# A change to a kernel

A Trainium2 kernel in raw Bass. Each change is traced through the code before it is run; then its result is given, and at the end why.

## The inputs

The reference program's inputs, by name, type and shape:

~~~text
x: float32 [6250, 256]
src: int32 [106250]
dst: int32 [106250]
L0_gnn_W_layer: float32 [256, 256]
L0_gnn_b_layer: float32 [256]
L0_gnn_w_a1: float32 [1, 256]
L0_gnn_b_a1: float32 [1]
L0_gnn_w_a2: float32 [1, 256]
L0_gnn_b_a2: float32 [1]
L0_mix_W_qkv: float32 [256, 768]
L0_mix_b_qkv: float32 [768]
L0_mix_W_out: float32 [256, 256]
L0_mix_b_out: float32 [256]
L0_ffn_router_w: float32 [8, 256]
L0_ffn_w1: float32 [8, 682, 256]
L0_ffn_w2: float32 [8, 256, 682]
L0_ffn_w3: float32 [8, 682, 256]
~~~

## The kernel

This version passes the check below. Parts that the changes do not touch are left out, as marked.

~~~python
from contextlib import ExitStack
import concourse.bass as bass
from concourse import mybir
ALU = mybir.AluOpType
ACT = mybir.ActivationFunctionType
AX = mybir.AxisListType
F32 = mybir.dt.float32
I32 = mybir.dt.int32
BF16 = mybir.dt.bfloat16
P = 128
N = 6250
C = 256
E = 106250
NT = 49
LAST = N - 48 * P
NB = 7
SW = NB * P
HEAD = 6 * P * P
ROWS6 = (E - HEAD) // P
REST6 = E - HEAD - ROWS6 * P
PAD0 = 64
NBK = 49
LAST_KEY = 63 * 256 + 127
KEY_BASE = 1 << 14
GT = 880
G = 4
NG = GT // G
RING = 8
XR = 10
TW = C + 2
DUMMY = NT * P
F = 682
FH = F // 2
FC = 6
FL = F - 5 * P
NE = 8
LATE = 2
MT = 105
REGION = 50 * P
RB = 7
SLOPE = 0.01
EPS = 1e-5
def build(nc, x, src, dst, w_h, w_hT, b_h, w_a, b_a, w_qkv, w_vT, b_qkv, w_out, b_out, b_cols, w_router, w13, w2, out):
    assert (E + NBK * 127) // P <= GT <= SW and ROWS6 < PAD0 and (2 * N + NE * 127) // P <= MT
    ctx = ExitStack()
    with ctx:
        def sem(name):
            return ctx.enter_context(nc.semaphore(name))
        psum_all = ctx.enter_context(nc.psum_tensor("psum", [P, 8 * 512], F32))
        def dram(name, shape, dt):
            return nc.dram_tensor(name, shape, dt).ap()
        table_d = dram("table", [DUMMY + 1, TW], F32)
        mix_d = dram("mix_inputs", [NT, P, 2 * C], F32)
        q2t_d, base_d = mix_d[:, :, 0:C], mix_d[:, :, C:2 * C]
        xs_d = dram("expert_in", [NE * REGION + P, TW], F32)
        ACC_W, W2_W, W13_W = NT * TW, NE * FC * C, NE * 2 * 2 * F
        R1, R2, R3, R4 = 0, ACC_W, ACC_W + W2_W, ACC_W + W2_W + W13_W
        arena = ctx.enter_context(nc.sbuf_tensor("arena", [P, 52900], F32))
        at = {1: R1, 2: R2, 3: R3, 4: R4}
        ends = {1: R3, 2: R3, 3: R4, 4: 52900}
        def take(region, width, dt=F32, parts=P):
            a = at[region]
            at[region] += width
            assert at[region] <= ends[region], (region, dict(at))
            v = arena[0:parts, a:a + width]
            return v if dt == F32 else v.bitcast(dt)
        def restart(region):
            at[region] = {1: R1, 2: R2, 3: R3, 4: R4}[region]
        w13_sb = arena[:, R3:R4]
        ident, ones, before, iota = take(4, P), take(4, P), take(4, P), take(4, P)
# ... lines 71 to 107 left out
        bweight = take(1, 1)
        at[2] = at[1]
        QK, VO, H0, ONE, A0 = 0, 2 * C, 3 * C, 4 * C, 4 * C + 1
        WW, HW = 4 * C + 3, C + 3
# ... lines 112 to 114 left out
        wvt_sb, wout_sb = take(2, 2 * C), take(2, 2 * C)
        bias = take(2, WW)
        bias_parts = take(2, H0 // 2, BF16)
        ones_b = take(2, P // 2, BF16)
        at_p = at[2]
        psum = [psum_all[:, i * 512:(i + 1) * 512] for i in range(8)]
        s = {}
        again = {}
        for j in range(8):
            again[f"mix_in{j}"] = (f"x_in{j}", 80)
        again["xs_in0"], again["router_in"] = ("x_in8", 80), ("x_in9", 16 * len(range(9, NT, XR)))
        for j in range(3):
            n = len(range(j, NT, 3))
            again[f"x2_out{j}"] = (f"h_out{j}", 16 * n)
            again[f"x2_out{j + 3}"] = (f"base_out{j}", 16 * n)
        again["x2_out6"], again["x2_out7"] = ("q2t_out0", 16 * len(range(0, NT, 3))), ("q2t_out1", 16 * len(range(1, NT, 3)))
        again["xs_in1"] = ("q2t_out2", 16 * len(range(2, NT, 3)))
        again["w2_in"], again["tails_in"] = ("weights_in", 16 * 11), ("edges_in", 96)
        for new, old_ in (("y_done", "h_done"), ("yo_ready", "h_taken"), ("gate_done", "qk_done"), ("mid_done", "vo_done"),
                          ("xs_turned", "q2_turned"), ("xst_ready", "q2t_ready"), ("up_done", "xn_turned"),
                          ("logits_done", "kn_ready"), ("xn2t_ready", "xnt_ready"), ("x2_ready", "base_ready")):
            again[new] = (old_, NT)
        def after(name, value):
            return value + again[name][1]
        def S(name):
            name = again.get(name, (name, 0))[0]
            if name not in s:
                s[name] = sem(name)
            return s[name]
        def due(value):
            return not isinstance(value, int) or value > 0
        class Order:
            def __init__(self, eng, name):
                self.eng, self.name, self.n = eng, name, 0
            def __call__(self, ins):
                self.n += 1
                ins.then_inc(S(self.name), 1)
                return ins
        def phase(eng, k):
            eng.drain().then_inc(S("stage_done"), 1)
            eng.wait_ge(S("stage_done"), 5 * k)
        wc = wcat.rearrange("p (k n) -> p k n", k=2)
        x_in = [take(2, C) for _ in range(XR)]
# ... lines 158 to 177 left out
        sums = take(2, NT + 1)
        fac = take(4, NT)
        kw_sb = take(4, 2 * C)
        a1_rows = take(2, P)
        a1t_at = at[4]
        a1t, same = take(4, GT), take(4, GT)
        bt_i = take(4, GT, I32)
        tile_f, tile_i = same, bt_i
        restart(2)
        acc = arena[:, R1:R1 + ACC_W]
        col_all = take(2, GT, I32)
        lane_all = take(2, GT, I32)
        lane_row = take(2, GT // 2, BF16)
        iota_b = take(2, P // 2, BF16)
        at[5], ends[5] = R3 + (NE - LATE) * 4 * F, R4
        rows_in = [take(2, G * TW) for _ in range(RING - 2)] + [take(5, G * TW) for _ in range(2)]
        hot = [take(5, G * P // 2, BF16) for _ in range(RING)]
        masked = [take(2, G * P) for _ in range(2)]
        member = [take(2, G * P) for _ in range(2)]
        weight = [take(2, G * P), take(5, G * P)]
        a2s = [take(2, G) for _ in range(2)]
        tile_max = take(2, G)
        nb = [take(2, G) for _ in range(2)]
        lin = take(2, G)
        lb = [take(2, 2 * G + 1) for _ in range(2)]
        dm0, dm = take(2, G), take(2, G)
        alpha = [take(2, G) for _ in range(RING)]
        score, leaky, zarg = take(2, G), take(2, G), take(2, G)
        wexp = [take(2, G) for _ in range(2)]
        at_gather = at[2]
        at[4] = a1t_at
        restart(2)
        MR = 8
        mix_in = [arena[:, R3 - 2 * C * (j + 1):R3 - 2 * C * j] for j in range(MR)]
        mix_q, mix_b = [m[:, 0:C] for m in mix_in], [m[:, C:2 * C] for m in mix_in]
        xn2t = [arena[:, R3 - 2 * C * MR - C * (j + 1):R3 - 2 * C * MR - C * j] for j in range(2)]
        W2_EARLY = (R3 - 2 * C * (MR + 1) - R2) // (FC * C)
        AHEAD = (R3 - at_gather) // (2 * C)
        rden = take(4, NT)
        st2 = [take(4, 6) for _ in range(2)]
        mv2 = take(4, 2 * NT)
        std2, rstd2, shift2 = take(4, NT), take(4, NT), take(4, NT)
        eps2 = take(4, 1)
        gate2 = take(4, NT)
        nidx, origin = take(4, NE), take(4, NE)
        restarts = take(4, NE * 2 * RB)
        top = take(4, 2 * RB)
# ... lines 225 to 236 left out
        restart(1)
        xs = [take(1, TW) for _ in range(2)]
        slot_gate = [take(1, 1) for _ in range(2)]
        unused = take(1, 1)
# ... lines 241 to 245 left out
        PW = 11 * P
# ... lines 247 to 252 left out
        def ds(i, n=1):
            return slice(i, i + n) if isinstance(i, int) else bass.ds(i, n)
        def tile_of(t, j):
            return t[j] if isinstance(j, int) else t[bass.ds(j, 1), :, :].rearrange("a p c -> (a p) c")
# ... lines 257 to 262 left out
        def halves(ap, d, h):
            return ap.rearrange("p (g h d) -> p g h d", h=2, d=d)[:, :, h, :]
        PIECES, BATCH = 5, 5
        SLOTS = PIECES * NT + 7
        LANE, GAP, EARLY = 10, 6, 2
        class Slots:
            def __init__(self, emit):
                self.emit, self.n = emit, 0
            def __call__(self, count):
                for _ in range(min(count, SLOTS - self.n)):
                    self.emit(self.n)
                    self.n += 1
        def tile_at(slot, lag):
            i, r = divmod(slot - lag, PIECES)
            return i if r == 0 and 0 <= i < NT else None
        def batch_at(slot, lag):
            b, r = divmod(slot - lag, PIECES * BATCH)
            return b if r == 0 and 0 < b < -(-NT // BATCH) else None
        def k_steps(tiles):
            return 2 * tiles + max(0, tiles - N // P)
        def first_sync(sp):
# ... lines 284 to 290 left out
            def ld(dst_, src_):
                sp.dma_start(dst_, src_).then_inc(S("weights_in"), 16)
            rows = "(k p) n -> p k n"
            x_tiles = x.rearrange("(t p) c -> t p c", p=P)
            def load_x(i):
                sp.dma_start(x_in[i % XR][:, :], x_tiles[i]).then_inc(S(f"x_in{i % XR}"), 16)
            for i in range(BATCH):
                load_x(i)
# ... lines 299 to 311 left out
            sp.wait_ge(S("zeros_ready"), 1)
            sp.dma_start(table_d[DUMMY:DUMMY + 1, :], zeros[0:1, 0:TW]).then_inc(S("cleared"), 16)
            sp.dma_start(out[NT * P:, :], zeros[:, 0:C]).then_inc(S("cleared"), 16)
            table_tiles = table_d[0:NT * P, :].rearrange("(t p) c -> t p c", p=P)
            sp.dma_start(xs_d[NE * REGION:NE * REGION + P, :], zeros[:, 0:TW]).then_inc(S("cleared"), 16)
            for i in range(NT):
                sp.wait_ge(S("h_taken"), i + 1)
                sp.dma_start(table_tiles[i], hb[i % 3][:, 0:TW]).then_inc(S(f"h_out{i % 3}"), 16)
                sp.wait_ge(S("base_ready"), i + 1)
                sp.dma_start(base_d[i], base[i % 3]).then_inc(S(f"base_out{i % 3}"), 16)
                if i + XR < NT:
                    load_x(i + XR)
# ... lines 324 to 334 left out
        def first_pool(pool):
# ... lines 336 to 352 left out
            pool.memset(wc[:, 1, ONE:ONE + 1], 0.0)
            pool.memset(bias[:, ONE:ONE + 1], 1.0).then_inc(S("pool_filled"), 1)
            pool.iota(tile_i[:, :], pattern=[[1, GT]], base=0, channel_multiplier=0)
            pool.iota(token_i[:, :], pattern=[[P, NT]], base=1, channel_multiplier=1)
# ... lines 357 to 436 left out
            def turn_all(to, of, sem):
                for b in range(NB):
                    last = nc.tensor.transpose(to[:, b * P:(b + 1) * P], of[:, b * P:(b + 1) * P], ident[:, :])
                    if b in (3, NB - 1):
                        last.then_inc(S(sem), 1)
# ... lines 442 to 462 left out
        def first_scalar(act):
            a = nc.scalar.activation
            def bucket(b):
                if b > 4:
                    act.wait_ge(S("hist_ready"), b - 4)
                a(sign_out[b % 4], row_f[:, :], ACT.Sign, bias=bound[:, b:b + 1], accum_out=above[:, b:b + 1])\
                    .then_inc(S("hist_ready"), 1)
            def deviations(b):
                t = slice(b * BATCH, min(NT, (b + 1) * BATCH))
                act.wait_ge(S("stats_done"), t.stop)
                var = mean_var.rearrange("p (t c) -> p t c", c=2)[:, t, 1]
                a(std[:, t], var, ACT.Sqrt, bias=eps[:, :]).then_inc(S("std_ready"), 1)
            def piece(s):
                b = batch_at(s, -9)
# ... lines 477 to 537 left out
            for k in range(8, 18):
                D = 1 << (k - 8)
                R = turn_r[0]
# ... lines 541 to 561 left out
                T = turn_t[0]
# ... lines 563 to 569 left out
        def first_vector(dve, o):
            v = nc.vector
            def stats(i):
                dve.wait_ge(S(f"x_in{i % XR}"), 16 * (i // XR) + 16)
                if i > 0:
                    dve.wait_ge(S("stats_done"), i)
                v.bn_stats(st6[i % 2][:, :], x_in[i % XR][:, :]).then_inc(S("ln_steps"), 1)
                dve.wait_ge(S("ln_steps"), i + 1)
                v.bn_aggr(mean_var[:, 2 * i:2 * i + 2], st6[i % 2][:, :]).then_inc(S("stats_done"), 1)
            def norms(b):
                dve.wait_ge(S("std_ready"), b + 1)
                t = slice(b * BATCH, min(NT, (b + 1) * BATCH))
                v.reciprocal(rstd[:, t], std[:, t]).then_inc(S("norms_ready"), 1)
                dve.wait_ge(S("norms_ready"), 2 * b + 1)
                v.scalar_tensor_tensor(shift_x[:, t], mean_var.rearrange("p (t c) -> p t c", c=2)[:, t, 0], -1.0, rstd[:, t],
                                       ALU.mult, ALU.mult).then_inc(S("norms_ready"), 1)
# ... lines 586 to 624 left out
            def piece(s):
                i = tile_at(s, 5)
                if i is not None:
# ... lines 628 to 630 left out
                    if i > 2:
                        dve.wait_ge(S(f"h_out{i % 3}"), 16 * (i // 3))
                        dve.wait_ge(S("a12_ready"), i - 2)
                    v.tensor_tensor(hb[i % 3][:, :], h_ps[:, 0:HW], bias[:, H0:H0 + HW], ALU.add).then_inc(S("h_taken"), 1)
                i = tile_at(s, 6)
                if i is not None:
                    dve.wait_ge(S("vo_done"), i + 1)
                    if i > 2:
                        dve.wait_ge(S(f"base_out{i % 3}"), 16 * (i // 3))
                    v.tensor_tensor(base[i % 3], vo_ps, x_in[i % XR][:, :], ALU.add).then_inc(S("base_ready"), 1)
                i = tile_at(s, 7)
                if i is not None:
# ... lines 643 to 702 left out
            def firsts():
# ... lines 704 to 707 left out
                W = 64 + NT
# ... lines 709 to 720 left out
            def negate(ap, by=-1.0):
                return v.tensor_scalar(ap, ap, by, None, ALU.mult)
            def exchange(to, of, lo, hi, pieces):
                v.tensor_tensor(lo(to), lo(of), hi(of), ALU.min)
                o(v.tensor_tensor(hi(to), lo(of), hi(of), ALU.max))
                slots(pieces)
                dve.wait_ge(S("v_steps"), o.n)
            def lift(to, ps, lo, hi, pieces):
                v.tensor_tensor(lo(to), lo(ps), hi(to), ALU.min)
                o(v.tensor_tensor(hi(to), lo(ps), hi(to), ALU.max))
                slots(pieces)
                dve.wait_ge(S("v_steps"), o.n)
            def parts(d):
                return (lambda x: halves(x, d, 0)), (lambda x: halves(x, d, 1))
# ... lines 735 to 784 left out
            for k in range(8, 18):
                D = 1 << (k - 8)
# ... lines 787 to 839 left out
        def mix_scalar(act):
            act.wait_ge(S("gt_copied"), 1)
            nc.scalar.activation(kscale[:, :], ksum_ps[:, 2:4], ACT.Sqrt)
            act.wait_ge(S("q4_ready"), NT)
            nc.scalar.activation(fac2[:, :], q4s[:, :], ACT.Sqrt).then_inc(S("roots_ready"), 1)
        def mix_tensor(pe):
            mm = nc.tensor.matmul
            pe.wait_ge(S("gt_copied"), 1)
            for ck in range(2):
                for cx in range(2):
                    last = mm(psum[4][:, ck * C:(ck + 1) * C], gt_sb[:, cx * C + ck * P:cx * C + ck * P + P], wc[:, cx, VO:VO + C],
                              start=(cx == 0), stop=(cx == 1))
            last.then_inc(S("kw_done"), 1)
# ... lines 853 to 884 left out
        def tables_tensor(pe):
            mm = nc.tensor.matmul
            H = GT // 2
# ... lines 888 to 901 left out
        def tables_vector(dve, o):
            v = nc.vector
            H = GT // 2
            o(v.tensor_copy(tile_f[:, :], tile_i[:, :]))
            o(v.tensor_scalar(bweight[:, :], lane_i[:, 0:1], -1.0, float(NT - 1), ALU.mult, ALU.add))
            dve.wait_ge(S("a12_ready"), NT)
            v.tensor_reduce(small[:, 0:1], a12.rearrange("p (t c) -> p t c", c=2)[:, :, 0], AX.X, ALU.min)\
                .then_inc(S("a2_least"), 1)
            dve.wait_ge(S("turned"), 1)
# ... lines 911 to 917 left out
            dve.wait_ge(S("least_turned"), 1)
            o(v.tensor_reduce(small[0:1, 1:2], psum[7][0:1, 0:P], AX.X, ALU.min))
            dve.wait_ge(S("v_steps"), o.n)
            v.memset(prod[0:NT, 0:1], 0.0)
# ... lines 922 to 924 left out
            for h in range(2):
                v.tensor_copy(same[:, h * H:(h + 1) * H], psum[1 + h][:, 0:H])
                v.tensor_copy(a1t[:, h * H:(h + 1) * H], psum[3 + h][:, 0:H])
                v.tensor_scalar(bt_i[0:1, h * H:(h + 1) * H], psum[5 + h][0:1, 0:H], -float(TW), float((NT - 1) * TW),
                                ALU.mult, ALU.add)
            v.tensor_copy(shift[:, :], psum[0][:, 0:1])
        def steady(eng, step, lag):
            for i in range(NG + lag):
                step(i, i % RING, i // RING)
        def live(i, lag, n=NG):
            return not isinstance(i, int) or 0 <= i - lag < n
        def gather_pool(pool):
            pool.wait_ge(S("cols_ready"), 1)
            def step(i, j, k):
                if live(i, 0):
                    if due((i - RING + 1) * G):
                        pool.wait_ge(S("product_done"), (i - RING + 1) * G)
                    for q in range(G):
                        t = i * G + q
                        pool.indirect_dma_start(rows_in[j][:, q * TW:(q + 1) * TW], None, table_d[:, :],
                                                bass.IndirectOffsetOnAxis(ap=col_all[:, t:t + 1], axis=0))\
                            .then_inc(S(f"rows_in{j}"), 16)
            steady(pool, step, 0)
        def gather_tensor(pe):
            mm = nc.tensor.matmul
            def step(i, j, k):
                if live(i, 2):
                    b, t = j % 2, i - 2
                    pe.wait_ge(S("shift_ready"), t + 1)
                    pe.wait_ge(S("member_ready"), t + 1)
                    if due(t - 1):
                        pe.wait_ge(S("z_ready"), t - 1)
                    for q in range(G):
                        last = mm(psum[2 + b][:, 2 * q:2 * q + 2], member[b][:, q * P:(q + 1) * P], lb[b][:, q:q + G + 2:G + 1],
                                  start=True, stop=True)
                    last.then_inc(S("edge_done"), 1)
                if live(i, 4):
                    b, g, t = j % 2, (j - 4) % RING, i - 4
                    for q in range(G):
                        pe.wait_ge(S("weight_ready"), t * G + q + 1)
                        if due((t - 1) * G + q + 1):
                            pe.wait_ge(S("acc_done"), (t - 1) * G + q + 1)
                        mm(psum[4 + q][:, 0:C + 1], weight[b][:, q * P:(q + 1) * P], rows_in[g][:, q * TW:q * TW + C + 1],
                           start=True, stop=True).then_inc(S("product_done"), 1)
                if live(i, 0):
                    b = j % 2
                    if due(i - 1):
                        pe.wait_ge(S("member_ready"), i - 1)
                    for q in range(G):
                        pe.wait_ge(S("masked_ready"), i * G + q + 1)
                        last = nc.tensor.transpose(psum[b][:, q * P:(q + 1) * P], masked[b][:, q * P:(q + 1) * P], ident[:, :])
                    last.then_inc(S("masked_turned"), 1)
            steady(pe, step, 4)
        def gather_scalar(act):
# ... lines 979 to 983 left out
            def step(i, j, k):
                if live(i, 0):
                    act.wait_ge(S("hot_ready"), i + 1)
                    if due(i - 1):
                        act.wait_ge(S("masked_turned"), i - 1)
                    for q in range(G):
                        a(masked[j % 2][:, q * P:(q + 1) * P], hot[j][:, q * P:(q + 1) * P], ACT.Copy,
                          scale=a2s[j % 2][:, q:q + 1]).then_inc(S("masked_ready"), 1)
                if live(i, 3):
                    b, t = (j - 3) % 2, i - 3
                    act.wait_ge(S("z_ready"), t + 1)
                    if due((t - 1) * G):
                        act.wait_ge(S("weight_ready"), (t - 1) * G)
                    a(wexp[b][:, :], zarg[:, :], ACT.Exp).then_inc(S("wexp_ready"), 1)
                    act.wait_ge(S("wexp_ready"), t + 1)
                    if due((t - 1) * G):
                        act.wait_ge(S("product_done"), (t - 1) * G)
                    for q in range(G):
                        a(weight[b][:, q * P:(q + 1) * P], hot[(j - 3) % RING][:, q * P:(q + 1) * P], ACT.Copy,
                          scale=wexp[b][:, q:q + 1]).then_inc(S("weight_ready"), 1)
                if live(i, 1):
                    b = (j - 1) % 2
                    act.wait_ge(S("max_done"), i)
                    if due(i - 2):
                        act.wait_ge(S("edge_done"), i - 2)
                    a(member[b][:, :], psum[b][:, :], ACT.Sign).then_inc(S("member_ready"), 1)
                    act.wait_ge(S("dm_ready"), i)
                    if due((i - RING) * G):
                        act.wait_ge(S("acc_done"), (i - RING) * G)
                    a(alpha[(j - 1) % RING][:, :], dm[:, :], ACT.Exp).then_inc(S("alpha_ready"), 1)
            steady(act, step, 3)
        def gather_vector(dve):
# ... lines 1016 to 1025 left out
            def exponents(i, j, part):
# ... lines 1027 to 1039 left out
                else:
                    dve.wait_ge(S("z_steps"), t * 2 + 2)
                    v.tensor_tensor(zarg[:, :], leaky[:, :], pm[:, :, 1], ALU.subtract).then_inc(S("z_ready"), 1)
            def add(i, j, q, columns):
                if not live(i, 5):
                    return
                t = i - 5
                if t == 0 and q == 0:
                    dve.wait_ge(S("acc_cleared"), 1)
                if q == 0:
                    dve.wait_ge(S("alpha_ready"), t + 1)
                dve.wait_ge(S("product_done"), t * G + q + 1)
                if due(t * G + q):
                    dve.wait_ge(S("acc_done"), t * G + q)
                here = acc[:, bass.ds(columns[q], C + 1)]
                v.scalar_tensor_tensor(here, here, alpha[(j - 5) % RING][:, q:q + 1], psum[4 + q][:, 0:C + 1],
                                       ALU.mult, ALU.add).then_inc(S("acc_done"), 1)
            def step(i, j, k):
# ... lines 1058 to 1097 left out
                                         ALU.mult, ALU.max).then_inc(S("nb_steps"), 1)
                    if due(t):
                        dve.wait_ge(S("shift_ready"), t)
                    if due(t - 1):
                        dve.wait_ge(S("dm_steps"), t - 1)
                    v.tensor_copy(lb[b][:, G:G + 1], lb[1 - b][:, 2 * G:2 * G + 1])
                    dve.wait_ge(S("nb_steps"), t + 1)
                    v.scalar_tensor_tensor(lin[:, :], nb[b][:, :], shift[:, :], a1t[:, ds(t * G, G)],
                                           ALU.subtract, ALU.add).then_inc(S("lin_steps"), 1)
                add(i, j, 3, columns)
                if live(i, 1):
                    dve.wait_ge(S("lin_steps"), t + 1)
                    v.scalar_tensor_tensor(lb[b][:, G + 1:2 * G + 1], lin[:, :], SLOPE, lin[:, :], ALU.mult, ALU.max)\
                        .then_inc(S("shift_ready"), 1)
                    dve.wait_ge(S("shift_ready"), t + 1)
                    if due(t):
                        dve.wait_ge(S("dm_ready"), t)
                    v.tensor_tensor(dm0[:, :], lb[b][:, G:2 * G], lb[b][:, G + 1:2 * G + 1], ALU.subtract)\
                        .then_inc(S("dm_steps"), 1)
# ... lines 1117 to 1121 left out
        def pairs(eng, step, lag, n=NT):
            step(0, 0)
            step(1, 1)
            with eng.Fori(1, n // 2) as k:
                step(k * 2, 0)
                step(k * 2 + 1, 1)
            for i in range(n - n % 2, n + lag):
                step(i, i % 2)
        NB2 = NT // RB
        assert NB2 * RB == NT
        NFULL = N // P
        LAST_LANES = N - NFULL * P
        def slot_of(i):
            return i % MR, i // MR
        def batch_of(i, lag):
            b, r = divmod(i - lag, RB)
            return b if r == 0 and 0 <= b < NB2 else None
        def route_sync(sp):
            out_tiles = out[0:NT * P, :].rearrange("(t p) c -> t p c", p=P)
            def load(i):
                j, k = slot_of(i)
                if k > 0:
                    sp.wait_ge(S(f"x2_out{j}"), after(f"x2_out{j}", 16 * k))
                    sp.wait_ge(S("xn2_ready"), i - MR + 1)
                sp.dma_start(mix_in[j], mix_d[i]).then_inc(S(f"mix_in{j}"), 16)
            def weights(e):
                sp.dma_start(w2_sb[:, e * FC * C:(e + 1) * FC * C], w2[:, e * FC * C:(e + 1) * FC * C]).then_inc(S("w2_in"), 16)
            sp.dma_start(router.rearrange("p (k n) -> p k n", k=2), w_router.rearrange("(k p) n -> p k n", p=P))\
                .then_inc(S("router_in"), 16)
            for i in range(AHEAD):
                load(i)
            phase(sp, 2)
            for i in range(AHEAD, MR):
                load(i)
            for i in range(NT):
                j, k = slot_of(i)
                sp.wait_ge(S("x2_ready"), after("x2_ready", i + 1))
                sp.dma_start(out_tiles[i], mix_b[j]).then_inc(S(f"x2_out{j}"), 16)
                if i >= 2 and i - 2 + MR < NT:
                    load(i - 2 + MR)
                q, r = divmod(i, 5)
                if r == 4 and q < 4:
                    width = LATE * 4 * F // 4
                    part = slice((NE - LATE) * 4 * F + q * width, (NE - LATE) * 4 * F + (q + 1) * width)
                    sp.dma_start(w13_sb[:, part], w13[:, part]).then_inc(S("w13_in"), 16)
                if r == 4 and 4 <= q < 4 + W2_EARLY:
                    weights(q - 4)
            for j in range(MR):
                sp.wait_ge(S(f"x2_out{j}"), after(f"x2_out{j}", 16 * len(range(j, NT, MR))))
            sp.wait_ge(S("xn2_ready"), NT)
            sp.wait_ge(S("logits_done"), after("logits_done", NT))
            for e in range(W2_EARLY, NE):
                weights(e)
            sp.wait_ge(S("tables2_ready"), 1)
            for e in range(NE):
                row = sp.value_load(zero_i[0:1, e:e + 1], min_val=0, max_val=NE * REGION - P)
                sp.dma_start(xs_d[bass.ds(row, P), :], zeros[:, 0:TW]).then_inc(S("tails_in"), 16)
            sp.wait_ge(S("tails_in"), after("tails_in", 16 * NE))
        def route_tensor(pe):
            mm = nc.tensor.matmul
            pe.wait_ge(S("router_in"), after("router_in", 16))
            def mix(i):
                j, k = slot_of(i)
                pe.wait_ge(S(f"mix_in{j}"), after(f"mix_in{j}", k * 16 + 16))
                if i > 1:
                    pe.wait_ge(S("half_ready"), i - 1)
                for c in range(2):
                    last = mm(psum[i % 2][:, 0:C], mix_q[j][:, c * P:(c + 1) * P], kw_sb[:, c * C:(c + 1) * C],
                              start=(c == 0), stop=(c == 1))
                last.then_inc(S("mix_done"), 1)
            def turn(t):
                pe.wait_ge(S("xn2_ready"), t + 1)
                if t > 1:
                    pe.wait_ge(S("xn2t_ready"), after("xn2t_ready", t - 1))
                row = acc[:, t * TW:t * TW + C]
                nc.tensor.transpose(psum[2 + t % 2][:, 0:P], row[:, 0:P], ident[:, :])
                nc.tensor.transpose(psum[2 + t % 2][:, P:C], row[:, P:C], ident[:, :]).then_inc(S("xn2_turned"), 1)
            def route(t):
                b, r = divmod(t, RB)
                pe.wait_ge(S("xn2t_ready"), after("xn2t_ready", t + 1))
                if r == 0 and b > 1:
                    pe.wait_ge(S("counts_ready"), b - 1)
                for c in range(2):
                    last = mm(psum[4 + b % 2][:, r * NE:(r + 1) * NE], xn2t[t % 2][:, c * P:(c + 1) * P],
                              router[:, c * NE:(c + 1) * NE], start=(c == 0), stop=(c == 1))
                last.then_inc(S("logits_done"), 1)
            def offsets(b):
                pe.wait_ge(S("counts_ready"), b + 1)
                if b > 0:
                    pe.wait_ge(S("slots_ready"), b)
                    mm(psum[6][:, 0:NE], ones[:, :], running[(b - 1) % 2][:, :], start=True, stop=False)
                mm(psum[6][:, 0:NE], before[:, :], lane_count[:, :], start=(b == 0), stop=True).then_inc(S("offsets_done"), 1)
            for i in range(NT + RB + 7):
                if i < NT:
                    mix(i)
                if 0 <= i - 5 < NT:
                    route(i - 5)
                if 0 <= i - 4 < NT:
                    turn(i - 4)
                b = batch_of(i, RB + 6)
                if b is not None:
                    offsets(b)
            pe.wait_ge(S("running_ready"), NB2)
            mm(psum[7][:, 0:NE], ones[:, :], running[(NB2 - 1) % 2][:, :], start=True, stop=True).then_inc(S("totals_done"), 1)
        def route_scalar(act):
            a = nc.scalar.activation
            for i in range(NT + RB + 7):
                if 0 <= i - 4 < NT:
                    t = i - 4
                    act.wait_ge(S("xn2_turned"), t + 1)
                    if t > 1:
                        act.wait_ge(S("logits_done"), after("logits_done", t - 1))
                    a(xn2t[t % 2][:, :], psum[2 + t % 2][:, 0:C], ACT.Copy).then_inc(S("xn2t_ready"), 1)
                if 0 <= i - 2 < NT:
                    t = i - 2
                    act.wait_ge(S("mv_done"), t + 1)
                    a(std2[:, t:t + 1], mv2[:, 2 * t + 1:2 * t + 2], ACT.Sqrt, bias=eps2[:, :]).then_inc(S("std2_ready"), 1)
                if 0 <= i - 3 < NT:
                    t = i - 3
                    act.wait_ge(S("norm2_ready"), t + 1)
                    a(acc[:, t * TW:t * TW + C], mix_b[t % MR], ACT.Identity, scale=rstd2[:, t:t + 1], bias=shift2[:, t:t + 1])\
                        .then_inc(S("xn2_ready"), 1)
                b = batch_of(i, RB + 6)
                if b is not None:
                    act.wait_ge(S("exponents_ready"), b + 1)
                    a(below[b % 2][:, :], below[b % 2][:, :], ACT.Exp).then_inc(S("exps_ready"), 1)
        def route_vector(dve, o):
            v = nc.vector
            acc3 = acc.rearrange("p (t c) -> p t c", c=TW)
            def step(ins):
                o(ins)
                dve.wait_ge(S("v_steps"), o.n)
# ... lines 1254 to 1268 left out
            def bc(ap):
                return ap.unsqueeze(2).to_broadcast([P, RB, NE])
            def choose(b):
                L = psum[4 + b % 2][:, 0:RB * NE]
# ... lines 1273 to 1285 left out
                E = below[b % 2]
# ... lines 1287 to 1302 left out
            def place(b):
                t = slice(b * RB, (b + 1) * RB)
                E = below[b % 2]
# ... lines 1306 to 1319 left out
            def second(b):
                t = slice(b * RB, (b + 1) * RB)
                dve.wait_ge(S(f"first_sent{b % 2}"), 16 * RB * (b // 2 + 1))
                dve.wait_ge(S("gates_ready"), b + 1)
                v.tensor_copy(acc3[:, t, C + 1], gate2[:, t]).then_inc(S("second_ready"), 1)
            for i in range(NT + RB + 10):
                if 0 <= i - 2 < NT:
                    t = i - 2
                    dve.wait_ge(S("x2_ready"), after("x2_ready", t + 1))
                    if t > 1:
                        dve.wait_ge(S("mv_done"), t - 1)
                    v.bn_stats(st2[t % 2][:, :], mix_b[t % MR]).then_inc(S("st_done"), 1)
                if i < NT:
                    j, k = slot_of(i)
                    dve.wait_ge(S("mix_done"), i + 1)
                    dve.wait_ge(S(f"mix_in{j}"), after(f"mix_in{j}", k * 16 + 16))
                    v.scalar_tensor_tensor(mix_b[j], psum[i % 2][:, 0:C], fac[:, i:i + 1], mix_b[j], ALU.mult, ALU.add)\
                        .then_inc(S("half_ready"), 1)
                if 0 <= i - 2 < NT:
                    dve.wait_ge(S("st_done"), t + 1)
                    v.bn_aggr(mv2[:, 2 * t:2 * t + 2], st2[t % 2][:, :]).then_inc(S("mv_done"), 1)
                if 0 <= i - 3 < NT:
                    u = i - 3
                    dve.wait_ge(S("std2_ready"), u + 1)
                    v.reciprocal(rstd2[:, u:u + 1], std2[:, u:u + 1]).then_inc(S("rstd2_ready"), 1)
                if 0 <= i - 1 < NT:
                    x = i - 1
                    here = mix_b[x % MR]
                    dve.wait_ge(S("half_ready"), x + 1)
                    v.scalar_tensor_tensor(here, acc[:, x * TW:x * TW + C], rden[:, x:x + 1], here, ALU.mult, ALU.add)\
                        .then_inc(S("x2_ready"), 1)
                if 0 <= i - 3 < NT:
                    dve.wait_ge(S("rstd2_ready"), u + 1)
                    v.scalar_tensor_tensor(shift2[:, u:u + 1], mv2[:, 2 * u:2 * u + 1], -1.0, rstd2[:, u:u + 1], ALU.mult, ALU.mult)\
                        .then_inc(S("norm2_ready"), 1)
                b = batch_of(i, RB + 5)
                if b is not None:
                    choose(b)
                b = batch_of(i, RB + 7)
                if b is not None:
                    place(b)
                b = batch_of(i, 2 * RB + 9)
                if b is not None and b < NB2 - 1:
                    second(b)
            dve.wait_ge(S("totals_done"), 1)
# ... lines 1365 to 1382 left out
        def dispatch_pool(pool):
            def send(b, k):
                for i in range(b * RB, (b + 1) * RB):
                    n = LAST_LANES if i == NFULL else P
                    to = bass.IndirectOffsetOnAxis(ap=pos_i[0:n, k * NT + i:k * NT + i + 1], axis=0)
                    name = f"first_sent{b % 2}" if k == 0 else "second_sent"
                    pool.indirect_dma_start(xs_d[:, :], to, acc[0:n, i * TW:(i + 1) * TW], None).then_inc(S(name), 16)
            for b in range(NB2 + 1):
                if b < NB2:
# ... lines 1392 to 1400 left out
        def experts_sync(sp):
            def step(i, b):
                if live(i, 0, MT):
                    if due(i - 1):
                        sp.wait_ge(S("fields_taken"), i - 1)
                    row = sp.value_load(row_i[0:1, i:i + 1], min_val=0, max_val=NE * REGION)
                    sp.dma_start(xs[b][:, :], xs_d[bass.ds(row, P), :]).then_inc(S(f"xs_in{b}"), 16)
            for i in range(MT):
                step(i, i % 2)
# ... lines 1410 to 1412 left out
            def turn(i):
                pe.wait_ge(S(f"xs_in{i % 2}"), after(f"xs_in{i % 2}", i // 2 * 16 + 16))
                if i > 0:
                    pe.wait_ge(S("xst_ready"), after("xst_ready", i))
                nc.tensor.transpose(psum[7][:, 0:P], xs[i % 2][:, 0:P], ident[:, :])
                nc.tensor.transpose(psum[7][:, P:C], xs[i % 2][:, P:C], ident[:, :]).then_inc(S("xs_turned"), 1)
            def product(to, i, weights):
                for c in range(2):
                    last = mm(to, weights(c), xst[i % 2][:, c * P:(c + 1) * P], start=(c == 0), stop=(c == 1))
                return last
            def hidden(i):
                gate_ps, mid_ps, up_ps = psum[3 * (i % 2)], psum[3 * (i % 2) + 1], psum[3 * (i % 2) + 2]
                def chunk(m, j):
                    return lambda c: picked[i % 2][:, c * PW + (5 * m + j) * P:c * PW + (5 * m + j + 1) * P]
                def ends(c):
                    return picked[i % 2][:, c * PW + 10 * P:(c + 1) * PW]
# ... lines 1429 to 1443 left out
            def output(i, e):
                pe.wait_ge(S("gg_ready"), i + 1)
                if i > 0:
                    pe.wait_ge(S("yo_ready"), after("yo_ready", i))
                for c in range(FC):
                    last = mm(psum[6][:, 0:C], gg[i % 2][:, c * P:(c + 1) * P],
                              w2_sb[:, bass.ds(e * (FC * C) + c * C, C)], start=(c == 0), stop=(c == FC - 1))
                last.then_inc(S("y_done"), 1)
            def expert(i):
                return pe.value_load(et_i[0:1, i:i + 1], min_val=0, max_val=NE - 1)
# ... lines 1454 to 1462 left out
        def experts_scalar(act):
# ... lines 1464 to 1468 left out
            def weighted(i):
                act.wait_ge(S("y_done"), after("y_done", i + 1))
                if i > 1:
                    act.wait_ge(S(f"added{i % 2}"), i // 2 * 16)
                act.wait_ge(S("fields_taken"), i + 1)
                a(yo[i % 2][:, :], psum[6][:, 0:C], ACT.Copy, scale=slot_gate[i % 2][:, :]).then_inc(S("yo_ready"), 1)
            for i in range(MT):
                gate_ps, mid_ps = psum[3 * (i % 2)], psum[3 * (i % 2) + 1]
# ... lines 1477 to 1497 left out
            def pick(i):
                e = dve.value_load(et_i[0:1, i:i + 1], min_val=0, max_val=NE - 1)
                if i > 1:
                    dve.wait_ge(S("up_done"), after("up_done", i - 1))
                of = w13_sb[:, bass.ds(e * (4 * F), 4 * F)].rearrange("p (k m n) -> p k m n", k=2, m=2)
                to = picked[i % 2].rearrange("p (k n) -> p k n", k=2)
                v.tensor_copy(to[:, :, 0:10 * P].rearrange("p k (m n) -> p k m n", m=2), of[:, :, :, FL:F])
                v.tensor_copy(to[:, :, 10 * P:PW].rearrange("p k (m n) -> p k m n", m=2), of[:, :, :, 0:P // 2])                    .then_inc(S("picked"), 1)
# ... lines 1506 to 1533 left out
        def experts_pool(pool):
            def step(i, b):
                pool.wait_ge(S("fields_taken"), i + 1)
                pool.wait_ge(S("yo_ready"), after("yo_ready", i + 1))
                if due(i):
                    pool.wait_ge(S(f"added{1 - b}"), (i + b) * 8)
                pool.sem_inc(S("pool_steps"), 1)
                pool.indirect_dma_start(out[:, :], bass.IndirectOffsetOnAxis(ap=slot_row[b][:, 0:1], axis=0), yo[b][:, :], None,
                                        compute_op=ALU.add).then_inc(S(f"added{b}"), 16)
            pairs(pool, step, 0, MT)
            for b in range(2):
                pool.wait_ge(S(f"added{b}"), 16 * len(range(b, MT, 2)))
        @block.sync
        def _(sp):
            first_sync(sp)
            phase(sp, 1)
            route_sync(sp)
            phase(sp, 3)
            experts_sync(sp)
        @block.gpsimd
        def _(pool):
            first_pool(pool)
            phase(pool, 1)
            gather_pool(pool)
            phase(pool, 2)
            dispatch_pool(pool)
            phase(pool, 3)
            experts_pool(pool)
        @block.vector
        def _(dve):
            o = Order(dve, "v_steps")
            first_vector(dve, o)
            mix_vector(dve, o)
            tables_vector(dve, o)
            phase(dve, 1)
            gather_vector(dve)
            phase(dve, 2)
            route_vector(dve, o)
            phase(dve, 3)
            experts_vector(dve)
        @block.tensor
        def _(pe):
            first_tensor(pe)
            mix_tensor(pe)
            tables_tensor(pe)
            phase(pe, 1)
            gather_tensor(pe)
            phase(pe, 2)
            route_tensor(pe)
            phase(pe, 3)
            experts_tensor(pe)
        @block.scalar
        def _(act):
            first_scalar(act)
            mix_scalar(act)
            phase(act, 1)
            gather_scalar(act)
            phase(act, 2)
            route_scalar(act)
            phase(act, 3)
            experts_scalar(act)
def kernel(**inputs):
# ... lines 1596 to 1623 left out
    for name, a in named.items():
        arrays[f"in_{name}"] = _np.ascontiguousarray(a)
        args.append(nc.dram_tensor(f"in_{name}", a.shape, _mybir.dt.from_np(a.dtype), kind="ExternalInput").ap())
    args.append(nc.dram_tensor("out", (NT * P + P, C), F32, kind="ExternalOutput").ap())
# ... lines 1628 to 1631 left out
~~~

## The check

Each version is built for the chip and then run in the instruction-level simulator with its race detector on. The run must end, and the outputs must be finite and agree with the reference within bounds. A version can fail by a data race, a semaphore race, a deadlock, NaN or inf, wrong values, a read of memory that it has not written, or a refusal by the build. The simulator fills memory that was never written with NaN and refuses most reads of bytes that still belong to an earlier tile.

## Change 1, to the kernel above

~~~diff
--- before.py
+++ after.py
@@ -121,7 +121,7 @@
         s = {}
         again = {}
         for j in range(8):
-            again[f"mix_in{j}"] = (f"x_in{j}", 80)
+            again[f"half_in{j}"] = (f"x_in{j}", 80)
         again["xs_in0"], again["router_in"] = ("x_in8", 80), ("x_in9", 16 * len(range(9, NT, XR)))
         for j in range(3):
             n = len(range(j, NT, 3))
@@ -204,15 +204,16 @@
         alpha = [take(2, G) for _ in range(RING)]
         score, leaky, zarg = take(2, G), take(2, G), take(2, G)
         wexp = [take(2, G) for _ in range(2)]
-        at_gather = at[2]
+        MS = 3
+        mix_in = [take(2, 2 * C) for _ in range(MS - 1)] + [take(5, 2 * C)]
+        mix_q, mix_b = [m[:, 0:C] for m in mix_in], [m[:, C:2 * C] for m in mix_in]
         at[4] = a1t_at
         restart(2)
         MR = 8
-        mix_in = [arena[:, R3 - 2 * C * (j + 1):R3 - 2 * C * j] for j in range(MR)]
-        mix_q, mix_b = [m[:, 0:C] for m in mix_in], [m[:, C:2 * C] for m in mix_in]
-        xn2t = [arena[:, R3 - 2 * C * MR - C * (j + 1):R3 - 2 * C * MR - C * j] for j in range(2)]
-        W2_EARLY = (R3 - 2 * C * (MR + 1) - R2) // (FC * C)
-        AHEAD = (R3 - at_gather) // (2 * C)
+        EARLY_HALVES = 4
+        half = [arena[:, R3 - C * (j + 1):R3 - C * j] for j in range(MR)]
+        xn2t = [arena[:, R3 - C * MR - C * (j + 1):R3 - C * MR - C * j] for j in range(2)]
+        W2_EARLY = (R3 - C * (MR + 2) - R2) // (FC * C)
         rden = take(4, NT)
         st2 = [take(4, 6) for _ in range(2)]
         mv2 = take(4, 2 * NT)
@@ -931,6 +932,9 @@
         def steady(eng, step, lag):
             for i in range(NG + lag):
                 step(i, i % RING, i // RING)
+        def mix_at(i):
+            m, r = divmod(i - 6, 4)
+            return m if r == 0 and 0 <= m < NT else None
         def live(i, lag, n=NG):
             return not isinstance(i, int) or 0 <= i - lag < n
         def gather_pool(pool):
@@ -948,8 +952,19 @@
         def gather_tensor(pe):
             mm = nc.tensor.matmul
             def step(i, j, k):
+                m = mix_at(i)
+                if m is not None:
+                    pe.wait_ge(S("z_ready"), i - 3)
+                    pe.wait_ge(S(f"mix_in{m % MS}"), m // MS * 16 + 16)
+                    for c in range(2):
+                        last = mm(psum[2][:, C:2 * C], mix_q[m % MS][:, c * P:(c + 1) * P], kw_sb[:, c * C:(c + 1) * C],
+                                  start=(c == 0), stop=(c == 1))
+                    last.then_inc(S("mix_done"), 1)
                 if live(i, 2):
                     b, t = j % 2, i - 2
+                    m = mix_at(i - 2)
+                    if m is not None:
+                        pe.wait_ge(S("half_ready"), m + 1)
                     pe.wait_ge(S("shift_ready"), t + 1)
                     pe.wait_ge(S("member_ready"), t + 1)
                     if due(t - 1):
@@ -1104,6 +1119,12 @@
                     dve.wait_ge(S("nb_steps"), t + 1)
                     v.scalar_tensor_tensor(lin[:, :], nb[b][:, :], shift[:, :], a1t[:, ds(t * G, G)],
                                            ALU.subtract, ALU.add).then_inc(S("lin_steps"), 1)
+                m = mix_at(i - 1)
+                if m is not None:
+                    dve.wait_ge(S("mix_done"), m + 1)
+                    dve.wait_ge(S(f"mix_in{m % MS}"), m // MS * 16 + 16)
+                    v.scalar_tensor_tensor(mix_b[m % MS], psum[2][:, C:2 * C], fac[:, m:m + 1], mix_b[m % MS], ALU.mult, ALU.add)\
+                        .then_inc(S("half_ready"), 1)
                 add(i, j, 3, columns)
                 if live(i, 1):
                     dve.wait_ge(S("lin_steps"), t + 1)
@@ -1138,25 +1159,35 @@
             return b if r == 0 and 0 <= b < NB2 else None
         def route_sync(sp):
             out_tiles = out[0:NT * P, :].rearrange("(t p) c -> t p c", p=P)
+            def load_mix(m):
+                sp.dma_start(mix_in[m % MS], mix_d[m]).then_inc(S(f"mix_in{m % MS}"), 16)
             def load(i):
                 j, k = slot_of(i)
                 if k > 0:
                     sp.wait_ge(S(f"x2_out{j}"), after(f"x2_out{j}", 16 * k))
                     sp.wait_ge(S("xn2_ready"), i - MR + 1)
-                sp.dma_start(mix_in[j], mix_d[i]).then_inc(S(f"mix_in{j}"), 16)
+                sp.dma_start(half[j], base_d[i]).then_inc(S(f"half_in{j}"), 16)
             def weights(e):
                 sp.dma_start(w2_sb[:, e * FC * C:(e + 1) * FC * C], w2[:, e * FC * C:(e + 1) * FC * C]).then_inc(S("w2_in"), 16)
             sp.dma_start(router.rearrange("p (k n) -> p k n", k=2), w_router.rearrange("(k p) n -> p k n", p=P))\
                 .then_inc(S("router_in"), 16)
-            for i in range(AHEAD):
+            for m in range(MS):
+                load_mix(m)
+            for m in range(NT):
+                sp.wait_ge(S("half_ready"), m + 1)
+                sp.dma_start(base_d[m], mix_b[m % MS]).then_inc(S(f"half_out{m % MS}"), 16)
+                sp.wait_ge(S(f"half_out{m % MS}"), 16 * (m // MS + 1))
+                if m + MS < NT:
+                    load_mix(m + MS)
+            for i in range(EARLY_HALVES):
                 load(i)
             phase(sp, 2)
-            for i in range(AHEAD, MR):
+            for i in range(EARLY_HALVES, MR):
                 load(i)
             for i in range(NT):
                 j, k = slot_of(i)
                 sp.wait_ge(S("x2_ready"), after("x2_ready", i + 1))
-                sp.dma_start(out_tiles[i], mix_b[j]).then_inc(S(f"x2_out{j}"), 16)
+                sp.dma_start(out_tiles[i], half[j]).then_inc(S(f"x2_out{j}"), 16)
                 if i >= 2 and i - 2 + MR < NT:
                     load(i - 2 + MR)
                 q, r = divmod(i, 5)
@@ -1180,15 +1211,6 @@
         def route_tensor(pe):
             mm = nc.tensor.matmul
             pe.wait_ge(S("router_in"), after("router_in", 16))
-            def mix(i):
-                j, k = slot_of(i)
-                pe.wait_ge(S(f"mix_in{j}"), after(f"mix_in{j}", k * 16 + 16))
-                if i > 1:
-                    pe.wait_ge(S("half_ready"), i - 1)
-                for c in range(2):
-                    last = mm(psum[i % 2][:, 0:C], mix_q[j][:, c * P:(c + 1) * P], kw_sb[:, c * C:(c + 1) * C],
-                              start=(c == 0), stop=(c == 1))
-                last.then_inc(S("mix_done"), 1)
             def turn(t):
                 pe.wait_ge(S("xn2_ready"), t + 1)
                 if t > 1:
@@ -1212,8 +1234,6 @@
                     mm(psum[6][:, 0:NE], ones[:, :], running[(b - 1) % 2][:, :], start=True, stop=False)
                 mm(psum[6][:, 0:NE], before[:, :], lane_count[:, :], start=(b == 0), stop=True).then_inc(S("offsets_done"), 1)
             for i in range(NT + RB + 7):
-                if i < NT:
-                    mix(i)
                 if 0 <= i - 5 < NT:
                     route(i - 5)
                 if 0 <= i - 4 < NT:
@@ -1239,7 +1259,7 @@
                 if 0 <= i - 3 < NT:
                     t = i - 3
                     act.wait_ge(S("norm2_ready"), t + 1)
-                    a(acc[:, t * TW:t * TW + C], mix_b[t % MR], ACT.Identity, scale=rstd2[:, t:t + 1], bias=shift2[:, t:t + 1])\
+                    a(acc[:, t * TW:t * TW + C], half[t % MR], ACT.Identity, scale=rstd2[:, t:t + 1], bias=shift2[:, t:t + 1])\
                         .then_inc(S("xn2_ready"), 1)
                 b = batch_of(i, RB + 6)
                 if b is not None:
@@ -1328,13 +1348,7 @@
                     dve.wait_ge(S("x2_ready"), after("x2_ready", t + 1))
                     if t > 1:
                         dve.wait_ge(S("mv_done"), t - 1)
-                    v.bn_stats(st2[t % 2][:, :], mix_b[t % MR]).then_inc(S("st_done"), 1)
-                if i < NT:
-                    j, k = slot_of(i)
-                    dve.wait_ge(S("mix_done"), i + 1)
-                    dve.wait_ge(S(f"mix_in{j}"), after(f"mix_in{j}", k * 16 + 16))
-                    v.scalar_tensor_tensor(mix_b[j], psum[i % 2][:, 0:C], fac[:, i:i + 1], mix_b[j], ALU.mult, ALU.add)\
-                        .then_inc(S("half_ready"), 1)
+                    v.bn_stats(st2[t % 2][:, :], half[t % MR]).then_inc(S("st_done"), 1)
                 if 0 <= i - 2 < NT:
                     dve.wait_ge(S("st_done"), t + 1)
                     v.bn_aggr(mv2[:, 2 * t:2 * t + 2], st2[t % 2][:, :]).then_inc(S("mv_done"), 1)
@@ -1344,8 +1358,9 @@
                     v.reciprocal(rstd2[:, u:u + 1], std2[:, u:u + 1]).then_inc(S("rstd2_ready"), 1)
                 if 0 <= i - 1 < NT:
                     x = i - 1
-                    here = mix_b[x % MR]
-                    dve.wait_ge(S("half_ready"), x + 1)
+                    j, k = slot_of(x)
+                    here = half[j]
+                    dve.wait_ge(S(f"half_in{j}"), after(f"half_in{j}", k * 16 + 16))
                     v.scalar_tensor_tensor(here, acc[:, x * TW:x * TW + C], rden[:, x:x + 1], here, ALU.mult, ALU.add)\
                         .then_inc(S("x2_ready"), 1)
                 if 0 <= i - 3 < NT:
~~~

### Trace

1. The hunks, in order.
- `again`: `mix_in0..7` loses its alias and `half_in0..7` takes it, on `x_in0..7` at 80.
- Layout: three `mix_in` slots (two in region 2, one in region 5), eight `half` buffers of 256 words below R3, `xn2t` moved, `W2_EARLY` given a new formula, and `AHEAD` replaced by `EARLY_HALVES = 4`.
- `mix_at`: tile m belongs to gather step 6+4m.
- `gather_tensor`: the mix matmul goes into `psum[2][:, C:2 * C]`, and the edge matmul gains a wait on `half_ready`.
- `gather_vector`: the half product reads that bank.
- `route_sync`: a loop loads `mix_d`, stores `base_d` and waits on `half_out`; `load` now fetches `base_d`.
- Route phase: `mix` and the old half product go; `half` replaces `mix_b`, and a `half_in` wait replaces the `half_ready` wait.

2. Do the new slots fit? R2 = 49*258 = 12642, W2_W = 8*6*256 = 12288, R3 = 24930.
Region 2 offsets: 880+880+440+64 = 2264; six `rows_in` of 1032 give 8456; `masked` and `member` give 10504; `weight[0]` gives 11016. The small tiles (8+4+8+4+18+8+32+12+8 = 102) give 11118. Two slots of 512 end at 12142, below 12288.
Region 5 starts at R3+16368 and has 5456 words. It holds 2064+2048+512+512 = 5136. Both asserts hold.

3. Do `half[0..3]` damage live data when loaded before phase 2? They cover offsets 11264 to 12288, above the gather buffers but over `mix_in[0]` (11118 to 11630) and `mix_in[1]` (11630 to 12142). SP issues `load(i)` only after all 49 passes of `sp.wait_ge(S(f"half_out{m % MS}"), 16 * (m // MS + 1))`. Each store follows `half_ready`, which follows `mix_done`. All readers of those slots are finished by then, and `base_d` has landed, since the full count of 16 is awaited.

4. Slot reuse for m=0, 3 and 48. Load 3 refills slot 0 after `half_ready` 1 and `half_out0` 16. PE and DVE then wait for `mix_in0` at 32. m=48 uses slot 0 and waits for 16*17 = 272, which seventeen loads (0, 3, ..., 48) supply. `base_d[m]` is overwritten only after DVE has waited for the load that read it. These counts agree.

5. Bank 2 in the gather. At i=6 PE waits for `z_ready` 3, so the exponents of edge t=2, the previous user of bank 2, are finished. The mix group then runs and closes. The edge matmul of t=4 follows into columns 0:8 of the same bank. Its start flag clears bits, not data, so the finished mix sum survives.
Could that edge write collide with DVE's read at step 7? DVE reads after `dve.wait_ge(S("nb_steps"), t + 1)` for t=6. The maxima behind that need the transposes of PE step 6, which PE issues after the edge matmul. The Trainium skill's TensorE page states that MATMULs complete in program order. The maxima's own wait is in lines left out, so this part rests on the data flow.
The next bank 2 write is at i=8, where `mix_at(6)` = 0 makes PE wait for `half_ready` 1. The last mix is at i = 6+4*48 = 198, inside the 220 live steps, and its guard falls at 200. PE step 8 waits on DVE step 7, which waits on PE step 6, so no cycle arises.

6. Inputs moved earlier: `fac` and `kw_sb` are taken from region 4 before `a1t_at`, so the later restart does not cover them. Their writers, and the final waits on `base_out` and `q2t_out`, stand in lines left out, so nothing is concluded there. The operands are legal: PE reads SBUF and writes PSUM, and DVE takes one PSUM tensor input.

7. Route phase. Tile x waits for `half_in{j}` at 80+16(k+1). `load` reuses a slot after `x2_out` and `xn2_ready`. `half_in0..7` rest on five `x_in` loads each, so 80 is right. For j=0, x=48 has k=6 and waits for 80+112 = 192, supplied by seven loads.

8. `W2_EARLY`. Before: (12288 - 512*9)//1536 = 7680//1536 = 5. After: (12288 - 256*10)//1536 = 9728//1536 = 6. Space: six experts take 9216 words and `xn2t` begins at offset 9728, so nothing overlaps.
Does the loop issue all six? The line is `if r == 4 and 4 <= q < 4 + W2_EARLY:` with `q, r = divmod(i, 5)` and i in 0..48:
- i=24: q=4, `weights(0)`
- i=29: q=5, `weights(1)`
- i=34: q=6, `weights(2)`
- i=39: q=7, `weights(3)`
- i=44: q=8, `weights(4)`
- q=9 with r=4 needs i=49. The last i is 48, with q=9, r=3.
So `weights(5)` is not issued here. The later loop `for e in range(W2_EARLY, NE)` starts at 6 and issues 6 and 7. Before the change it started at 5 and covered 5, 6 and 7.

9. Consequence. Seven loads raise `w2_in` by 112, to 176+112 = 288 on `weights_in`. All eight would reach 304. The `w2_in` wait lies in lines left out of the expert code. `output` picks its expert from a register through `w2_sb[:, bass.ds(e * (FC * C) + c * C, C)]`, so any safe wait must cover all eight loads. The passing code supplied exactly eight. A wait for the full 128 cannot be met by 112, and no printed later line loads w2. PE would then stop, `y_done` would stop with it, and so would the ScalarE and Pool waits after it. If no full wait existed, expert 5 would instead multiply by leftover gather bytes.

10. Remaining places: the change nets new semaphores for `mix_in0..2` and `half_out0..2`. The count used by hidden code cannot be formed, so a refusal there is only a small possibility. The w13 late parts are loaded after phase 2, by which time `mix_in[2]` is dead.

11. Weighing: the gather overlap is ordered by the printed lines and the inferred maxima wait. The missing `weights(5)` is certain on every schedule. It should show as a wait on `w2_in` that is never met once the expert phase is reached, so the forecast is a hang. Wrong values from stale expert 5 weights is the lesser alternative.

Verdict before the run: it deadlocks (chance of passing: 4 in 100).

### Result

The version deadlocked.

~~~text
DeadlockException: Deadlock detected!
simulate(): machine quiescent with 22 timeline(s) still parked — deadlock:
  core 0 I-1030: parked on SemWait { wait: SyncWait { sync_type: semaphore, id: 139, ant_name: Some("fields_taken"), wait_mode: sem_ge_imm, wait_value: Some(1), wait_reg: None }, receive_overhead_ns: 0 }
  core 0 I-24439: parked on SemWait { wait: SyncWait { sync_type: semaphore, id: 232, ant_name: Some("gate_sig"), wait_mode: sem_ge_imm, wait_value: Some(1), wait_reg: None }, receive_overhead_ns: 7 }
  core 0 I-37351: parked on SemWait { wait: SyncWait { sync_type: semaphore, id: 107, ant_name: Some("weights_in"), wait_mode: sem_ge_imm, wait_value: Some(304), wait_reg: None }, receive_overhead_ns: 12 }
  core 0 I-52399: parked on SemWait { wait: SyncWait { sync_type: semaphore, id: 242, ant_name: Some("q2_turned"), wait_mode: sem_ge_imm, wait_value: Some(50), wait_reg: None }, receive_overhead_ns: 8 }
[cut]
~~~

## Trying a fix

Steps 8 and 9 found this fault: weights(5) is skipped, so weights_in ends at 288 while I-37351 waits for 304. The q2_turned wait for 50, xs_turned's first count, likely follows from it. The message is cut. The repair must supply the sixth early load.

~~~diff
--- before.py
+++ after.py
@@ -1196,5 +1196,5 @@
                     part = slice((NE - LATE) * 4 * F + q * width, (NE - LATE) * 4 * F + (q + 1) * width)
                     sp.dma_start(w13_sb[:, part], w13[:, part]).then_inc(S("w13_in"), 16)
-                if r == 4 and 4 <= q < 4 + W2_EARLY:
+                if (r == 4 or i == NT - 1) and 4 <= q < 4 + W2_EARLY:
                     weights(q - 4)
             for j in range(MR):
~~~

At i = 48, q = 9 now issues weights(5); the later loop adds 6 and 7, so weights_in reaches 176 + 128 = 304. Expert 5 covers offsets 7680 to 9216, below xn2t at 9728, and its gather users ended before phase 2. The early loads before it keep their places. The expert phase never got past this wait, so a second fault or wrong values could still show there, but the printed orders and counts favour a pass. Chance of passing: 88 in 100.

The patched version passed the check.

The pass confirms that the added trip at i = 48 closes the deadlock; the patched version was not run on a chip. It cures the fault, keeps six early loads and gives up nothing of the change. "The repair must supply the sixth early load" is too strict: expert 5 needs one load, and `for e in range(W2_EARLY, NE)` could issue it if it started at 5.

## Why change 1 failed

The rule comes from the code: the scheduled loop and the remainder loop must together issue each expert's weights once. Before the change `W2_EARLY` was 5, exactly the number of trips that the scheduled loop has, so the remainder began at the first expert not yet loaded. A chip would hang too (not run), since the debugging page of the Trainium skill names unsatisfiable semaphore waits as a cause of hangs.

The trace in hindsight. Steps 8 and 9 decided it, and both hold. Step 9 inferred the full wait from left-out expert code; the message confirms its value and makes its placement on PE likely. Step 5 leaned partly on the unseen wait of the maxima, and step 6 left the writers of `fac` and `kw_sb` open; the patched version keeps those lines, and its pass shows no fault there in the simulator. Step 10's doubt about the number of semaphores is closed as well, since the failing version was built and ran.

To carry over. When a layout change alters a derived count such as `W2_EARLY` that splits work between a scheduled loop and a remainder loop, recompute it and check that the first loop has enough trips to issue that many, or that the remainder starts where the first loop stops, then compare the total with the wait.
